# A change to a kernel

A Trainium2 kernel in raw Bass. Each change is traced through the code before it is run; then its result is given, and at the end why.

## The inputs

From the reference program:

~~~python
kernel_name = 'mk_adaln_d1_jaxref_r4_e0b12a'
_drawn_inputs = setup_inputs
def setup_inputs(seed: int=0):
    np.random.seed(seed)
    _w = jnp.asarray
    def _L0_attn_setup():
        import jax, jax.numpy as jnp
        import numpy as np
        key = jax.random.key(seed)
        k1, k2, k3 = jax.random.split(key, 3)
        N, S, D = (8, 512, 256)
        x = jax.random.normal(k1, (N, S, D), dtype=jnp.float32)
        std = np.sqrt(2.0 / D).astype(np.float32)
        w_lhs = jax.random.normal(k2, (1, 1, D), dtype=jnp.float32) * std
        w_rhs = jax.random.normal(k3, (1, 1, D), dtype=jnp.float32) * std
        return {'x': x, 'w_lhs': w_lhs, 'w_rhs': w_rhs}
    _L0_attn_in = _L0_attn_setup()
    def _L0_ffn_setup():
        import jax, jax.numpy as jnp
        import numpy as np
        HIDDEN = 256
        INTER = 1024
        key = jax.random.key(seed)
        k1, k2, k3, k4, k5 = jax.random.split(key, 5)
        hidden_states = jax.random.normal(k1, (4, 512, HIDDEN), dtype=jnp.float32)
        W1 = jax.random.normal(k2, (HIDDEN, INTER), dtype=jnp.float32) * (1.0 / np.sqrt(HIDDEN))
        b1 = jax.random.normal(k3, (INTER,), dtype=jnp.float32) * 0.02
        W2 = jax.random.normal(k4, (INTER, HIDDEN), dtype=jnp.float32) * (1.0 / np.sqrt(INTER))
        b2 = jax.random.normal(k5, (HIDDEN,), dtype=jnp.float32) * 0.02
        return {'hidden_states': hidden_states, 'W1': W1, 'b1': b1, 'W2': W2, 'b2': b2}
    _L0_ffn_in = _L0_ffn_setup()
    _L0_c = _w((lambda *s: np.random.randn(*s).astype(np.float32) * 0.05)(8, 256))
    _L0_wmod = _w((lambda *s: np.random.randn(*s).astype(np.float32) * 0.05)(256, 6 * 256) * 256 ** (-0.5))
    _d = {'L0_attn_x': _L0_attn_in['x'], 'L0_attn_w_lhs': _L0_attn_in['w_lhs'], 'L0_attn_w_rhs': _L0_attn_in['w_rhs'], 'L0_ffn_W1': _L0_ffn_in['W1'], 'L0_ffn_b1': _L0_ffn_in['b1'], 'L0_ffn_W2': _L0_ffn_in['W2'], 'L0_ffn_b2': _L0_ffn_in['b2'], 'L0_c': _L0_c, 'L0_wmod': _L0_wmod}
    _x0 = _d['L0_attn_x']
    _d['L0_attn_x'] = jax.random.normal(jax.random.fold_in(jax.random.key(seed), 1), (8, 1024, 256), dtype=_x0.dtype)
    del _x0
    return _d
def setup_inputs(seed=0):
    import zlib
    import numpy as np
    out = dict(_drawn_inputs(seed))
    spreads = {}
    factors = {'L0_attn_w_lhs': 8.0, 'L0_attn_w_rhs': 8.0, 'L0_ffn_b1': 8.0, 'L0_ffn_b2': 8.0}
    for name, (base, spread) in spreads.items():
        noise = np.random.default_rng([zlib.crc32(name.encode()), seed]).standard_normal(out[name].shape)
        drawn = base * np.exp(spread * noise) if base else spread * noise
        out[name] = jnp.asarray(drawn.astype(out[name].dtype))
    for name, factor in factors.items():
        out[name] = (out[name] * factor).astype(out[name].dtype)
    return out
~~~

## The kernel

This version passes the check below. Parts that the changes do not touch are left out, as marked.

~~~python
from contextlib import ExitStack
import concourse.bass as bass
from concourse import mybir
F32 = mybir.dt.float32
F32R = mybir.dt.float32r
ALU = mybir.AluOpType
ACT = mybir.ActivationFunctionType
AX = mybir.AxisListType
P = 128
EPS = 1e-5
BEFORE_STEPS = {
    "pe": """
        MA.0+ T0.0+ MF.1+ MF.0+ SA.0+ T0.1+
    """,
    "act": """
        MA.0+ T0.0+ T0.1+
    """,
    "dve": """
        L1.0+ SI.0+ N0.0+ L1.1+ T0.0+ N0.1+ T0.1+
    """,
    "pool": """
        L1.0+ N0.0+ L1.1+ N0.1+
    """,
    "sp": """
    """,
}
FIRST_STEPS = {
    "pe": """
        MF.2 MF.3 SC.0 SC.1 MD.0 SC.2 SC.3 SC.4 SC.5 MB.0 SC.6 SC.7 AU.0 AU.1 AV.0 WR.0 AV.1 MB.1 AV.2 AV.3 AV.4
        AV.5 AV.6 AV.7 TP.0
    """,
    "act": """
        WS.0 N1.0+ EU.0 EU.1 EU.2 EX.0 MC.0 EU.3 L1.0+ EX.1 EX.2 TH.0+ EX.3 N1.1+ EX.4 EX.5 RL.0+ EX.6 N2.0
        EX.7 TH.1+ RL.1+ T2.0
    """,
    "dve": """
        MF.0 WQ.0 SC.0 SC.1 L1.0+ SC.2 GA.0 SC.3 BH.0+ SC.4 SC.5 SU.0 SU.1 SC.6 SC.7 SU.2 SB.0 SB.1 SU.3 SB.2
        L1.1+ AV.0 SB.3 SB.4 AV.1 AV.2 BH.1+ SB.5 AV.3 TH.0+ SB.6 AV.4 SB.7 XG.0 AV.5 AV.6 TH.1+ AV.7 XG.1
        T2.0 VO.0
    """,
    "pool": """
        L1.0+ WS.0 XC.0 WQ.0 L1.1+ XC.1 XC.2 XC.3 L2.0 L2.1
    """,
    "sp": """
        GB.0 SH.0+ AM.0 XT.1+ RH.0+ SH.1+ RH.1+ X0.0+
    """,
}
SECOND_STEPS = {
    "pe": """
        SC.0 SC.1 F.0- SC.2 F.1- SC.3 F.2- SC.4 SC.5 G.0- F.3- F.4- SC.6 F.5- G.1- G.2- SC.7 F.6- G.3- F.7-
        G.4- G.5- G.6- G.7- F.8- F.9- F.10- G.8- F.11- AV.0 AV.1 F.12- F.13- G.9- AV.2 G.10- G.11- F.14- AV.3
        F.15- AV.4 AV.5 G.12- G.13- AV.6 AV.7 G.14- G.15-
    """,
    "act": """
        N2.1- VN.0 F.0- F.1- V.0 F.2- VN.1 F.3- T2.1- F.4- N1.0+ F.5- F.6- V.1 F.7- L1.0+ MP.0 F.8- F.9- EX.0
        SM.0 EX.1 SM.1 F.10- EX.2 F.11- N1.1+ EX.3 SM.2 TH.0+ F.12- MP.1 SM.3 F.13- EX.4 SM.4 EX.5 SM.5 TH.1+
        N2.0 EX.6 SM.6 EX.7 SM.7 F.14- F.15- MC.0 RL.0+ RL.1+ T2.0
    """,
    "dve": """
        SC.0 XG.2- B2.1- SC.1 XG.3- VL.0 SC.2 SC.3 ST.0 V.0 QT.0 SC.4 ST.1 VL.1 L1.0+ SC.5 ST.2 ST.3 T2.1-
        SC.6 SC.7 QT.1 MX.0 V.1 BH.0+ VP.0+ OUT.0- SB.0 SB.1 L1.1+ SB.2 SM.0 SM.1 SB.3 MX.1 MX.2 AV.0 AV.1
        SM.2 BH.1+ AV.2 XG.0 SB.4 SB.5 SM.3 TH.0+ SM.4 AV.3 SB.6 SM.5 AV.4 SB.7 B2.0 AV.5 SM.6 TH.1+ SM.7 AV.6
        AV.7 XG.1 OUT.1- T2.0
    """,
    "pool": """
        F.0- F.1- F.2- F.3- L1.0+ XC.0 F.4- XC.1 F.5- F.6- F.7- F.8- XC.2 F.9- L1.1+ F.10- F.11- L2.0 F.12-
# ... lines 67 to 73 left out
STEPS = {
# ... lines 75 to 99 left out
LAST_STEPS = {
# ... lines 101 to 124 left out
AFTER_STEPS = {
# ... lines 126 to 142 left out
class Phase:
    def __init__(self, orders, which, turn_base):
        suffixes = {"-": "prev", "+": "next"}
        self.steps = {}
        for engine, order in orders.items():
            self.steps[engine] = []
            for step in order.split():
                if suffixes.get(step[-1], "this") in which:
                    kind, number = step.rstrip("+-").split(".")
                    self.steps[engine].append((kind, int(number)))
        self.has = which
        self.turn_base = turn_base
        self.turns = [step for step in self.steps["dve"] if step[0] in ("TH", "T2")]
    def turn(self, b, kind, n):
        return self.turn_base(b) + self.turns.index((kind, n))
def phases(NB):
    made = {}
    def add(name, which, turn_base, steps):
        made[name] = Phase(steps, which, turn_base)
        return len(made[name].turns)
# ... lines 163 to 170 left out
def block_kernel(nc, x, w_lhs, w_rhs, W1, b1, W2, b2, cT, wmod, out):
    NB, ROWS, D = x.shape
    FF = W1.shape[1]
    T = ROWS // P
    DK = D // P
    FT = FF // P
    HR = ROWS // 2
    HT = T // 2
    QP = 32
    Q = P // QP
    RING = 3
    VW = D + 2
    VP = D + 4
    assert T == 8 and DK == 2 and FT == 8 and HR == 512 and NB >= 4
    NF = 2 * FT
    first_col = [P * j for j in range(T)]
    first_col[3], first_col[7] = 2 * P, 6 * P
    QCOLS = [(0, 1, 2), (1, 2, 3), (2, 3), (0, 3)]
    UPPER, TURNS = 26, 6
    PACKED = [0, 3, 6, 8]
    MAX_ORDER = [3, 0, 1, 2]
    PH = phases(NB)
    x_rows = x.rearrange("b (h t p) d -> b h p t d", p=P, h=2)
    out_rows = out.rearrange("b (h t p) d -> b h p t d", p=P, h=2)
    mod_rows = nc.dram_tensor("mod_rows", [NB, 4, D], F32, kind="Internal").ap()
    score_blocks = nc.dram_tensor("score_blocks", [2, P, Q * 2 * P], F32, kind="Internal").ap()
    quarter_blocks = nc.dram_tensor("quarter_blocks", [2, P, Q * TURNS * QP], F32, kind="Internal").ap()
    max_rows = nc.dram_tensor("max_rows", [2, P, HT], F32, kind="Internal").ap()
    block_rows = nc.dram_tensor("block_rows", [P, D * HT], F32, kind="Internal").ap()
    with ExitStack() as ctx:
        sb = lambda name, shape, dt=F32: ctx.enter_context(nc.sbuf_tensor(name, shape, dt))
        psum = lambda name, shape: ctx.enter_context(nc.psum_tensor(name, shape, F32))
        sem = lambda name: ctx.enter_context(nc.semaphore(name))
        ident = sb("ident", [P, P])
        W1hi, W1lo = sb("W1hi", [P, DK, FF], F32R), sb("W1lo", [P, DK, FF], F32R)
        W2hi, W2lo = sb("W2hi", [P, FT, D], F32R), sb("W2lo", [P, FT, D], F32R)
# ... lines 207 to 210 left out
        attn_mod, gb_b2, gb_all = sb("attn_mod", [P, 2, D]), sb("gb_b2", [P, D]), sb("gb_all", [P, D])
        S = sb("S", [P, T, ROWS])
# ... lines 213 to 219 left out
        with nc.sbuf_tensor("W1_sb", [P, DK, FF], F32) as W1_sb, nc.sbuf_tensor("W2_sb", [P, FT, D], F32) as W2_sb:
            pass
        with nc.sbuf_tensor("stage", [P, 2, Q, HT, 2, QP], F32) as stage, \
                nc.sbuf_tensor("stage_lr", [P, T, P], F32) as stage_lr, nc.sbuf_tensor("soft", [P, RING, T, P], F32) as soft:
            stage_q = [q.rearrange("p a b -> p (a b)")[:, 0:Q * TURNS * QP] for q in (soft[:, RING - 1], stage_lr[:])]
        Phi, Plo = sb("Phi", [P, RING, T, P], F32R), sb("Plo", [P, RING, T, P], F32R)
        with nc.sbuf_tensor("L_first", [P, DK, ROWS], F32) as L_first, nc.sbuf_tensor("R_first", [P, DK, ROWS], F32) as R_first:
# ... lines 227 to 229 left out
        with nc.sbuf_tensor("V_unsplit", [P, T, 2 * VP], F32) as V_unsplit:
            V_first = V_unsplit[:, :, VP:VP + VW]
        V = sb("V", [P, T, 2 * VP], F32R)
        sb("behind_V", [P, 96])
        x_cur = sb("x_cur", [P, T, D])
        x_mlp = sb("x_mlp", [P, T, D])
        ln_v, ln_t = sb("ln_v", [P, HT, D]), sb("ln_t", [P, HT, D])
# ... lines 237 to 245 left out
        mv2, nm2, rs2 = sb("mv2", [P, T, 2]), sb("nm2", [P, T]), sb("rs2", [P, T])
# ... lines 247 to 265 left out
        col = [psum("col0", [P, HR]), psum("col1", [P, HR])]
# ... lines 267 to 282 left out
        scale_mod_in, shift_mod_in, gb_b2_in, gb_in = sem("scale_mod_in"), sem("shift_mod_in"), sem("gb_b2_in"), sem("gb_in")
# ... lines 284 to 287 left out
        modT_mm, mod_mm, mod_step = sem("modT_mm"), sem("mod_mm"), sem("mod_step")
# ... lines 289 to 301 left out
        blocks_done, blocks_stored, turned, feat_mod = sem("blocks_done"), sem("blocks_stored"), sem("turned"), sem("feat_mod")
# ... lines 303 to 305 left out
        xc_done, xg_done = sem("xc_done"), sem("xg_done")
        ln1_stats, ln1_mv, ln1_eps, ln1_rstd, ln1_done = sem("ln1_stats"), sem("ln1_mv"), sem("ln1_eps"), sem("ln1_rstd"), sem("ln1_done")
        ln1_power, ln2_power = sem("ln1_power"), sem("ln2_power")
        ln2_eps, ln2_rstd, ln2_done = sem("ln2_eps"), sem("ln2_rstd"), sem("ln2_done")
# ... lines 310 to 317 left out
        def wait(eng, semaphore, value):
            if not (isinstance(value, int) and value <= 0):
                eng.wait_ge(semaphore, value)
        def wait_apart(eng, semaphore, value):
            eng.wait_ge(semaphore, value)
            eng.sem_inc(passed, 1)
        def over_batches(eng, part):
            part(-1, PH["before"])
            part(0, PH["first"])
            part(1, PH["second"])
            with eng.Fori(2, NB - 1) as b:
                part(b, PH["middle"])
            part(NB - 1, PH["last"])
            part(NB, PH["after"])
        block = ctx.enter_context(nc.Block())
        @block.sync
        def _(sp):
# ... lines 335 to 351 left out
            def store_blocks(turn):
                sp.wait_ge(blocks_done, turn + 1)
                sp.dma_start(block_rows, blocks[:]).then_inc(blocks_stored, 16)
            def load_turned(turn, without_dma):
                sp.wait_ge(blocks_stored, 16 * (turn - without_dma) + 16)
                for q in range(Q):
                    cols = slice(q * DK * P, (q + 1) * DK * P)
                    sp.dma_start(blocks[q * QP:(q + 1) * QP, :].rearrange("a (i f) -> a i f", i=Q),
                                 block_rows[:, cols].rearrange("(i a) f -> a i f", a=QP)).then_inc(turned, 16)
            def part(b, ph):
                f = b - 1
                for kind, n in ph.steps["sp"]:
# ... lines 364 to 410 left out
                    elif kind == "XT":
                        if n == 1 and ph is not PH["first"]:
                            sp.wait_ge(v_ln, HT * (2 * b + 1))
                        else:
                            sp.wait_ge(blocks_done, ph.turn(b, "TH", 0) + 1 if n == 1 else ph.turn(b, "T2", 1) + 1)
                        sp.dma_start(ln_t[:], x_rows[b + 1, n]).then_inc(ln1_in, 16)
                    elif kind == "X1":
                        sp.wait_ge(xg_done, T // 2 * b)
                        sp.dma_start(x_cur[:, HT:T, :], x_rows[b, 1]).then_inc(x_in[1], 16)
                    elif kind == "X0":
                        sp.wait_ge(xg_done, T // 2 * b + 2)
                        if ph is PH["first"]:
                            sp.wait_ge(ln2_done, 1)
                        sp.dma_start(x_cur[:, 0:HT, :], x_rows[b + 1, 0]).then_inc(x_in[0], 16)
                    elif kind == "O0":
                        sp.wait_ge(out_done, 4 * f + 2)
                        sp.dma_start(out_rows[f, 0], x_mlp[:, 0:HT, :]).then_inc(stored[0], 16)
                    elif kind == "OT":
                        sp.wait_ge(tile_out if n < HT - 1 else last_out, n + 1 if n < HT - 1 else 1)
                        sp.dma_start(out_rows[f, 1][:, n, :], x_mlp[:, HT + n, :]).then_inc(stored[1], 16)
                    elif kind == "O1":
                        if ph is PH["after"]:
# ... lines 433 to 435 left out
                        sp.dma_start(out_rows[f, 1][:, 2 * n:2 * n + 2, :],
                                     x_mlp[:, HT + 2 * n:HT + 2 * n + 2, :]).then_inc(stored[1], 16)
            part(0, PH["first"])
            part(1, PH["second"])
# ... lines 440 to 446 left out
        def _(pe):
            def wmod_part(kk, m, start, width):
                staged, at = (wmod_a, m * D) if m < 2 else (wmod_b, (m - 2) * D)
                return staged[:, kk, at + start:at + start + width]
            def keep_busy(count):
                for _ in range(count):
                    nc.tensor.matmul(score[0][:, 0:P], ident[:], ident[:], start=True, stop=True)
            def modulation_by_feature(part, modT):
                for k in range(DK):
                    for kk in range(DK):
                        last = nc.tensor.matmul(modT[:, k * NB:(k + 1) * NB], wmod_part(kk, part, k * P, P), siluT[:, kk, :],
                                                start=(kk == 0), stop=(kk == DK - 1))
                return last
            def part(b, ph):
                f = b - 1
                def second_layer(i):
# ... lines 463 to 465 left out
                    if i == 0:
                        pe.wait_ge(xg_done, T // 2 * f + T // 2)
                    elif it == 0 and apart:
                        pe.wait_ge(av_read, T * NB)
# ... lines 470 to 484 left out
                for kind, n in ph.steps["pe"]:
# ... lines 486 to 542 left out
                        if it == 0:
                            pe.wait_ge(feat_done, DK * (ph.turn_base(b) + half))
                        pe.wait_ge(col_read, NF * f + n + 1)
                        tile, cols = slice(it * P, (it + 1) * P), slice(half * HR, (half + 1) * HR)
                        for kk in range(DK):
                            nc.tensor.matmul(col[n % 2][:], W1hi[:, kk, tile], h2hi[:, kk, cols], start=(kk == 0), stop=False)
                            nc.tensor.matmul(col[n % 2][:], W1hi[:, kk, tile], h2lo[:, kk, cols], start=False, stop=False)
                            last = nc.tensor.matmul(col[n % 2][:], W1lo[:, kk, tile], h2hi[:, kk, cols], start=False, stop=(kk == DK - 1))
                        last.then_inc(col_done, 1)
                    elif kind == "G":
                        second_layer(n)
                    elif kind == "GT":
                        pe.wait_ge(hid_lo_done, NF * f + NF - 1)
                        pe.wait_ge(hid_hi_done, NF * f + NF)
                        for t in range(HT):
                            o, cols = last_acc[t], slice(t * P, (t + 1) * P)
                            for i in (NF - 2, NF - 1):
                                slot, it = i % RING, i % FT
                                nc.tensor.matmul(o, hid_hi[:, slot, cols], W2hi[:, it, :], start=False, stop=False, skip_group_check=True)
                                nc.tensor.matmul(o, hid_hi[:, slot, cols], W2lo[:, it, :], start=False, stop=False, skip_group_check=True)
                                if i == NF - 1 and t == 0:
                                    pe.wait_ge(last_lo_done, 1)
                                last = nc.tensor.matmul(o, hid_lo[:, slot, cols], W2hi[:, it, :], start=False, stop=(it == FT - 1), skip_group_check=True)
                            last.then_inc(tile_done, 1)
                    elif kind == "MA":
                        pe.wait_ge(pool_const, 2)
                        keep_busy(16)
                        pe.wait_ge(silu_step, 1)
                        pe.wait_ge(wmod_a_in, 16)
                        for at, m in enumerate((1, 0)):
                            last = modulation_by_feature(m, mod_a_ps[:, at * DK * NB:(at + 1) * DK * NB])
                            if at == 0:
                                keep_busy(1)
                        last.then_inc(modT_mm, 1)
                        keep_busy(1)
                    elif kind == "T0":
                        pe.wait_ge(v_first[n], HT)
                        if n == 1:
                            pe.wait_ge(modT_ready, 2)
                        for kk in range(DK):
                            for t in range(HT):
                                last = nc.tensor.transpose(featT_ps[n][kk][:, t * P:(t + 1) * P], V_first[:, n * HT + t, kk * P:(kk + 1) * P], ident[:])
                            last.then_inc(featT_done, 1)
                        if n == 0:
                            keep_busy(3)
                    elif kind == "SA":
                        pe.wait_ge(l_ready, DK)
                        pe.wait_ge(r_ready, DK)
                        for kk in range(DK):
                            nc.tensor.matmul(score[0][:, 0:HR], L_first[:, kk, 0:P], R_first[:, kk, 0:HR], start=(kk == 0), stop=(kk == DK - 1))
                    elif kind == "MF":
# ... lines 594 to 597 left out
                        if n == 3:
                            last.then_inc(modT_mm, 1)
                    elif kind == "MD":
                        pe.wait_ge(row_cols_ready, 1)
                        nc.tensor.transpose(by_batch_ps, row_cols, ident[:]).then_inc(mod_mm, 1)
                    elif kind == "WR":
                        pe.wait_ge(w_ready, 2)
# ... lines 605 to 610 left out
                    elif kind == "TP":
                        pe.wait_ge(ln2_done, 1)
                        for kk in range(DK):
                            for t in range(HT):
                                last = nc.tensor.transpose(first_turn[kk][:, t * P:(t + 1) * P], ln_t[:, t, kk * P:(kk + 1) * P], ident[:])
                            last.then_inc(featT_done if kk == 0 else blocks_done, 1)
                    elif kind == "AU":
                        if n == 0:
# ... lines 619 to 640 left out
                            nc.tensor.matmul(o, Phi[:, slot, t, :], V[:, t, 0:VW], start=(t == 0), stop=False)
                            nc.tensor.matmul(o[:, 0:D], Phi[:, slot, t, :], V[:, t, VP:VP + D], start=False, stop=False)
                        pe.wait_ge(plo_done, T * (b - 1) + n + 1)
                        for t in range(T):
                            last = nc.tensor.matmul(o, Plo[:, slot, t, :], V[:, t, VP:VP + VW], start=False, stop=(t == T - 1))
                        last.then_inc(av_done, 1)
            over_batches(pe, part)
        @block.scalar
        def _(act):
            act.wait_ge(c_in, 16)
            nc.scalar.activation(sig, cT_sb, ACT.Exp, scale=-1.0).then_inc(sig_step, 1)
            act.sem_inc(col_read, 2)
            def part(b, ph):
                f = b - 1
                for kind, n in ph.steps["act"]:
                    if kind == "F":
                        act.wait_ge(col_done, NF * f + n + 1)
                        if n >= 2:
                            act.wait_ge(hid_lo_done, NF * f + n - 1)
                        nc.scalar.activation(hid[:, n % 2, :], col[n % 2][:], ACT.Relu, bias=b1T[:, n % FT:n % FT + 1]).then_inc(col_read, 1)
                        act.wait_ge(col_read, NF * f + n + 3)
                        if n >= RING:
                            act.wait_ge(acc_done, NF * f + n - RING + 1)
                        nc.scalar.activation(hid_hi[:, n % RING, :], hid[:, n % 2, :], ACT.Copy).then_inc(hid_hi_done, 1)
                    elif kind in ("TH", "T2"):
                        mod = mod_a if kind == "TH" else mod_b
                        if kind == "TH":
                            act.wait_ge(mod_a_ready, b + 1)
                        else:
                            act.wait_ge(mod_b_ready, (b if n == 0 else f) + 1)
                        turn, cols = ph.turn(b, kind, n), slice(n * HR, (n + 1) * HR)
                        by_tensor = ph is PH["first"] and kind == "T2"
                        if not by_tensor:
                            act.wait_ge(turned, 16 * Q * (turn if ph is PH["first"] else turn - 1) + 16 * Q)
                        for kk in range(DK):
                            wait(act, feat_done, DK * turn + kk - 1)
                            rows, feature = featT[:, kk, :].rearrange("p (t i r) -> p t i r", t=HT, r=QP), by_feature[:, kk]
                            if by_tensor:
                                rows, feature = featT[:, kk, :], first_turn[kk]
                                act.wait_ge(featT_done if kk == 0 else blocks_done, 2 * DK + 1 if kk == 0 else turn + 1)
                            nc.scalar.activation(rows, feature, ACT.Identity, scale=mod[:, kk:kk + 1],
                                                 bias=mod[:, DK + kk:DK + kk + 1]).then_inc(feat_mod, 1)
                            act.wait_ge(feat_mod, DK * turn + kk + 1)
                            if kind == "TH":
                                if n == 0 and kk == 0:
                                    act.wait_ge(scores_done, T * b + T)
                                if ph is PH["first"] and n == 0 and kk == 0:
                                    act.wait_ge(roots_ready, 2)
                                nc.scalar.activation(Lhi[:, kk, cols], featT[:, kk, :], ACT.Copy, scale=root[:, kk:kk + 1])
                                nc.scalar.activation(Rhi[:, kk, cols], featT[:, kk, :], ACT.Copy, scale=root_r[:, kk:kk + 1]).then_inc(feat_hi, 1)
                            else:
                                nc.scalar.activation(h2hi[:, kk, cols], featT[:, kk, :], ACT.Copy).then_inc(feat_hi, 1)
                    elif kind == "MP":
                        act.wait_ge(scores_read, T * b + HT * (n + 1))
                        act.wait_ge(max_loaded, 16 * (2 * b + n - 1))
                        nc.scalar.activation(max_ps[:, n * HR:(n + 1) * HR].rearrange("p (a r) -> p a r", a=HT), max_in[n].rearrange("p (r a) -> p a r", a=HT), ACT.Copy).then_inc(max_done, 1)
                    elif kind == "RL":
                        cols = slice(n * HR, (n + 1) * HR)
                        for kk in range(DK):
                            act.wait_ge(feat_done, DK * ph.turn(b, "TH", n) + kk + 1)
                            nc.scalar.activation(Rlo[:, kk, cols], Llo[:, kk, cols].bitcast(F32), ACT.Copy, scale=sign_r[:, kk:kk + 1]).then_inc(right_lo, 1)
                    elif kind == "WS":
                        act.wait_ge(bias_in, 32)
                        act.wait_ge(w_in, 32)
                        nc.scalar.activation(W1hi[:], W1_sb[:], ACT.Copy).then_inc(w_hi_ready, 1)
                        nc.scalar.activation(W2hi[:], W2_sb[:], ACT.Copy).then_inc(w_hi_ready, 1)
                    elif kind == "L1" and n == 0:
                        nc.scalar.activation(mod_a[:], mod_cols[:, b + 1, 0:2 * DK], ACT.Copy).then_inc(mod_a_ready, 1)
                    elif kind == "MA":
                        act.wait_ge(modT_mm, 1)
                        modT = mod_a_ps.rearrange("p (n b) -> p b n", b=NB)
                        nc.scalar.activation(mod_cols[:, :, 0:DK], modT[:, :, 0:DK], ACT.Identity, bias=1.0).then_inc(modT_ready, 1)
# ... lines 713 to 731 left out
                    elif kind == "VN":
# ... lines 733 to 735 left out
                        for t in range(HT):
                            i = n * HT + t
                            nc.scalar.activation(ln_v[:, t, :], x_cur[:, i, :], ACT.Identity, scale=rs1[:, i:i + 1], bias=nb1[:, i:i + 1]).then_inc(v_mean, 1)
                    elif kind == "V":
                        act.wait_ge(v_ln, HT * (2 * b + n - 1))
# ... lines 741 to 767 left out
                    elif kind == "N2":
                        batch = b if n == 0 else f
                        if n == 1:
                            act.wait_ge(blocks_done, ph.turn_base(b))
                        elif "next" in ph.has:
                            act.wait_ge(blocks_done, ph.turn(b, "TH", 1) + 1)
                        else:
                            act.wait_ge(blocks_done, ph.turn(b, "T2", 1) + 1)
                        act.wait_ge(ln2_rstd, 2 * batch + n + 1)
                        for t in range(HT):
                            i = n * HT + t
                            last = nc.scalar.activation(ln_t[:, t, :], x_cur[:, i, :], ACT.Identity, scale=rs2[:, i:i + 1], bias=nb2[:, i:i + 1])
                        last.then_inc(ln2_done, 1)
            over_batches(act, part)
        @block.vector
        def _(dve):
            V_ = nc.vector
# ... lines 785 to 789 left out
            def silu():
                dve.wait_ge(sig_step, 1)
                V_.tensor_scalar(sig1, sig, 1.0, None, ALU.add).then_inc(sig_step, 1)
                dve.wait_ge(sig_step, 2)
                V_.reciprocal(sig2, sig1).then_inc(sig_step, 1)
                dve.wait_ge(sig_step, 3)
                V_.tensor_tensor(siluT, cT_sb, sig2, ALU.mult).then_inc(silu_step, 1)
            def modulation_by_feature(first, modT):
                modT = modT.rearrange("p (n b) -> p b n", b=NB)
                for n in range(2):
                    V_.tensor_scalar(mod_cols[:, :, (first + n) * DK:(first + n + 1) * DK], modT[:, :, n * DK:(n + 1) * DK],
                                     1.0 - n, None, ALU.add).then_inc(modT_ready, 1)
            def gates():
                g = mod_b_ps[:, 2 * DK * NB:4 * DK * NB].rearrange("p (m k b) -> p m k b", m=2, k=DK)
# ... lines 804 to 811 left out
                ga, gb = mags[:, 0, :, :], out[:, 2, :, :]
                V_.scalar_tensor_tensor(ga, signs[:, 0, :, :], -1.0, ga, ALU.add, ALU.mult).then_inc(mod_step, 1)
                V_.scalar_tensor_tensor(gb, signs[:, 1, :, :], -1.0, mags[:, 1, :, :], ALU.add, ALU.mult).then_inc(mod_step, 1)
                dve.wait_ge(mod_step, 6)
                mod = mod_cols[:].rearrange("p b (n k) -> p n k b", k=DK)
                V_.tensor_tensor(out[:, 0, :, :], mod[:, 0, :, :], ga, ALU.mult)
                V_.tensor_tensor(out[:, 1, :, :], mod[:, 1, :, :], ga, ALU.mult)
                V_.tensor_tensor(out[:, 3, :, :], gb, b2T[:].unsqueeze(2).broadcast_to([P, DK, NB]), ALU.mult).then_inc(row_cols_ready, 1)
            def part(b, ph):
                f = b - 1
                for kind, n in ph.steps["dve"]:
                    if kind == "SC":
                        if ph is PH["first"] and n == 7:
                            dve.wait_ge(modT_mm, 1)
                        dve.wait_ge(scores_done, T * b + n + 1)
                        if ph is PH["first"]:
# ... lines 828 to 844 left out
                    elif kind == "SU":
                        if n == 0:
                            dve.wait_ge(max_done, 1)
                        tile, most = S[:, 0:HT, n * P:(n + 1) * P], first_max[0][:, n * P:(n + 1) * P].unsqueeze(1)
                        V_.tensor_tensor(tile, tile, most.broadcast_to([P, HT, P]), ALU.subtract).then_inc(sub_upper, 1)
                    elif kind == "SB" and ph is PH["first"]:
                        if n == 0:
# ... lines 852 to 855 left out
                        tile, most = S[:, rows, n * P:(n + 1) * P], first_max[n // HT][:, n % HT * P:(n % HT + 1) * P].unsqueeze(1)
                        V_.tensor_tensor(tile, tile, most.broadcast_to(list(tile.shape)), ALU.subtract).then_inc(sub_done, 1)
                    elif kind == "SB":
                        tile, h, t = soft[:, n % RING, :, :], n // HT, n % HT
# ... lines 860 to 875 left out
                        if h == 0:
                            dve.wait_ge(scores_turned[n // 2], 16 * Q * b)
                            V_.tensor_tensor(by_quarter(tile[:, HT:T]), lower[:, n // 2, :, :, n % 2, :].rearrange("p u v r -> p v u r"),
                                             by_quarter(most.broadcast_to([P, HT, P])), ALU.subtract).then_inc(sub_done, 1)
                        else:
                            V_.tensor_tensor(tile[:, 0:HT], s_upper[:, :, t, :], most.broadcast_to([P, HT, P]), ALU.subtract).then_inc(sub_done, 1)
                    elif kind == "ST":
                        dve.wait_ge(scores_read, T * b + n + 1)
# ... lines 884 to 912 left out
                    elif kind == "AV":
# ... lines 914 to 923 left out
                        if ph is PH["first"]:
                            V_.tensor_tensor(x_cur[:, n, :], product, x_cur[:, n, :], ALU.add).then_inc(av_read, 1)
                        else:
                            V_.scalar_tensor_tensor(x_cur[:, n, :], product, inv_sum[:], x_cur[:, n, :], ALU.mult, ALU.add).then_inc(av_read, 1)
                        dve.wait_ge(av_read, e)
                        V_.bn_stats(stats[:, n % HT, :], x_cur[:, n, :]).then_inc(x2_stats, 1)
                        wait_apart(dve, x2_stats, e)
                        V_.bn_aggr(mv2[:, n, :], stats[:, n % HT, :]).then_inc(x2_mv, 1)
                    elif kind == "MF":
                        dve.wait_ge(modT_mm, 2)
                        dve.wait_ge(bias_in, 32)
                        modulation_by_feature(2, mod_b_ps)
# ... lines 936 to 954 left out
                    elif kind == "N0":
                        dve.wait_ge(ln1_rstd, n + 1)
                        for i in range(n * HT, n * HT + 2):
                            V_.tensor_scalar(V_first[:, i, 0:D], x_cur[:, i, :], nm1[:, i:i + 1], rs1[:, i:i + 1], ALU.add, ALU.mult).then_inc(v_first[n], 1)
                    elif kind == "T0":
                        cols = slice(n * HR, (n + 1) * HR)
                        if n == 0:
                            dve.wait_ge(modT_ready, 2)
                            dve.wait_ge(scale_in, 32)
                            V_.tensor_tensor(mod_r[:].rearrange("p (n k) -> p n k", k=DK), mod_cols[:, 0, 0:2 * DK].rearrange("p (n k) -> p n k", k=DK),
                                             wr[:].unsqueeze(1).broadcast_to([P, 2, DK]), ALU.mult).then_inc(mod_r_ready, 1)
                            dve.wait_ge(mod_r_ready, 1)
                        for kk in (1, 0):
# ... lines 968 to 970 left out
                            V_.tensor_scalar(R_first[:, kk, cols], featT_ps[n][kk], mod_r[:, kk:kk + 1], mod_r[:, DK + kk:DK + kk + 1],
                                             ALU.mult, ALU.add).then_inc(r_ready, 1)
                    elif kind == "V":
                        tiles = slice(n * HT, (n + 1) * HT)
                        dve.wait_ge(v_hi, 2 * b + n - 1)
                        V_.tensor_tensor(V[:, tiles, 0:D], ln_v[:], V[:, tiles, VP:VP + D].bitcast(F32), ALU.subtract).then_inc(v_done, 1)
                    elif kind in ("BH", "B2"):
# ... lines 978 to 980 left out
                        else:
                            turn = ph.turn(b, "T2", n)
                            dve.wait_ge(ln2_done, 2 * (b if n == 0 else f) + n + 1)
                        wait(dve, feat_mod, DK * turn)
                        chunks = ln_t[:].rearrange("p t (k q r) -> p k t q r", k=DK, r=QP)
                        V_.transpose(by_chunk[:, 0], chunks[:, 0])
                        V_.transpose(by_chunk[:, 1], chunks[:, 1]).then_inc(blocks_done, 1)
                    elif kind in ("TH", "T2"):
                        turn, cols = ph.turn(b, kind, n), slice(n * HR, (n + 1) * HR)
                        for kk in range(DK):
                            dve.wait_ge(feat_hi, DK * turn + kk + 1)
                            if kind == "TH":
                                V_.scalar_tensor_tensor(Llo[:, kk, cols], featT[:, kk, :], root[:, kk:kk + 1],
# ... lines 994 to 1001 left out
                    elif kind == "OT":
# ... lines 1003 to 1005 left out
                        dve.wait_ge(tile_mul, HT)
                        V_.tensor_tensor(x_mlp[:, T - 1, :], ln_v[:, HT - 1, :], x_mlp[:, T - 1, :], ALU.add).then_inc(last_out, 1)
                    elif kind == "OUT":
                        if n == 0:
                            dve.wait_ge(gb_in, 16 * b)
                            dve.wait_ge(xg_done, T // 2 * b)
                        for a in range(2):
                            if a == 0:
# ... lines 1014 to 1019 left out
                            dve.wait_ge(acc_mul, 4 * f + 2 * n + a + 1)
                            V_.tensor_tensor(x_mlp[:, tiles, :], acc[:, a, :, :], x_mlp[:, tiles, :], ALU.add).then_inc(out_done, 1)
                    elif kind == "VL":
                        if n == 0:
                            dve.wait_ge(scale_mod_in, 16 * (b + 1))
                        dve.wait_ge(v_mean, HT * (b + n))
                        V_.tensor_tensor(ln_v[:], ln_v[:], attn_mod[:, 0:1, :].broadcast_to([P, HT, D]), ALU.mult).then_inc(v_ln, HT)
                    elif kind == "WQ":
                        dve.wait_ge(scale_in, 32)
                        for m, w in enumerate((wl, wr)):
                            V_.tensor_scalar(w_sign[:, m, :], w[:], 0.0, 2.0, ALU.is_ge, ALU.mult).then_inc(w_step, 1)
                            V_.tensor_scalar(w_abs[:, m, :], w[:], -1.0, None, ALU.mult).then_inc(w_step, 1)
                        dve.wait_ge(w_step, 4)
                        for m, w in enumerate((wl, wr)):
                            V_.tensor_tensor(w_abs[:, m, :], w_abs[:, m, :], w[:], ALU.max).then_inc(w_abs_ready, 1)
                        V_.tensor_scalar(w_sign[:, 0, :], w_sign[:, 0, :], -1.0, None, ALU.add).then_inc(w_step, 1)
                        dve.wait_ge(w_step, 5)
                        V_.scalar_tensor_tensor(sign_r[:], w_sign[:, 1, :], -1.0, w_sign[:, 0, :], ALU.add, ALU.mult).then_inc(w_abs_ready, 1)
                    elif kind == "VP":
                        dve.wait_ge(ln1_done, 2 * b + 1)
                        dve.wait_ge(v_done, 2 * b)
                        dve.wait_ge(scale_mod_in, 16 * (b + 2))
                        V_.tensor_tensor(ln_v[:], ln_t[:], attn_mod[:, 0:1, :].broadcast_to([P, HT, D]), ALU.mult).then_inc(v_ln, HT)
                    elif kind == "VO":
                        for half in range(2):
                            V_.memset(V[:, :, half * VP + D:half * VP + D + 1].bitcast(F32), 1.0)
                            V_.memset(V[:, :, half * VP + D + 1:half * VP + VW].bitcast(F32), 0.0)
                    elif kind == "XG":
                        batch = b if n < 2 else f
                        if n in (0, 2):
                            wait(dve, stored[n // 2], 16 * batch if n == 0 else 32 * batch + 16)
                            dve.wait_ge(gb_b2_in, 16 * (batch + 1))
                        V_.tensor_tensor(x_mlp[:, 2 * n:2 * n + 2, :], x_cur[:, 2 * n:2 * n + 2, :],
                                        gb_b2[:].unsqueeze(1).broadcast_to([P, 2, D]), ALU.add).then_inc(xg_done, 1)
            over_batches(dve, part)
        @block.gpsimd
        def _(pool):
            G = nc.gpsimd
            G.memset(ident[:], 0.0).then_inc(pool_const, 1)
            pool.wait_ge(pool_const, 1)
            G.affine_select(out=ident[:], in_=ident[:], compare_op=ALU.not_equal, fill=1.0, base=0,
                            pattern=[[-1, P]], channel_multiplier=1).then_inc(pool_const, 1)
            pool.wait_ge(const_ready, 1)
            def statistics(mv, nm, rs, nb, h, eps_done, power_done, rstd_done, count):
                tiles = slice(h * HT, (h + 1) * HT)
                G.tensor_scalar(nm[:, tiles], mv[:, tiles, 0], -1.0, 0.0, ALU.mult, ALU.add)
                G.tensor_scalar(var_eps[:], mv[:, tiles, 1], 1.0, EPS, ALU.mult, ALU.add).then_inc(eps_done, 1)
                pool.wait_ge(eps_done, count)
                G.tensor_tensor(rs[:, tiles], var_eps[:], half_power[:], ALU.pow).then_inc(power_done, 1)
                pool.wait_ge(power_done, count)
                G.tensor_tensor(nb[:, tiles], nm[:, tiles], rs[:, tiles], ALU.mult).then_inc(rstd_done, 1)
            def part(b, ph):
                f = b - 1
                for kind, n in ph.steps["pool"]:
                    if kind == "F":
                        pool.wait_ge(hid_hi_done, NF * f + n + 1)
                        G.tensor_tensor(hid_lo[:, n % RING, :], hid[:, n % 2, :], hid_hi[:, n % RING, :].bitcast(F32),
                                        ALU.subtract).then_inc(hid_lo_done, 1)
                    elif kind == "OT":
                        for t in range(HT - 1):
                            pool.wait_ge(tile_mul, t + 1)
                            G.tensor_tensor(x_mlp[:, HT + t, :], ln_v[:, t, :], x_mlp[:, HT + t, :], ALU.add).then_inc(tile_out, 1)
                    elif kind == "L1":
                        if "prev" in ph.has:
                            wait_apart(pool, v_ln, HT * (2 * b + n - 1))
                        wait_apart(pool, ln1_mv, HT * (2 * b + 3 + n))
                        statistics(mv1, nm1, rs1, nb1, n, ln1_eps, ln1_power, ln1_rstd, 2 * b + 3 + n)
                    elif kind == "L2":
                        wait_apart(pool, x2_mv, T * b + HT * (n + 1))
                        statistics(mv2, nm2, rs2, nb2, n, ln2_eps, ln2_power, ln2_rstd, 2 * b + n + 1)
                    elif kind == "N0":
                        pool.wait_ge(ln1_rstd, n + 1)
                        for i in range(n * HT + 2, (n + 1) * HT):
                            G.tensor_scalar(V_first[:, i, 0:D], x_cur[:, i, :], nm1[:, i:i + 1], rs1[:, i:i + 1], ALU.add, ALU.mult).then_inc(v_first[n], 1)
                    elif kind == "WQ":
                        pool.wait_ge(w_abs_ready, 3)
                        G.tensor_tensor(w_root[:], w_abs[:], root_power[:], ALU.pow).then_inc(w_power, 1)
                        pool.wait_ge(w_power, 1)
                        G.tensor_tensor(root[:], w_root[:, 0, :], w_root[:, 1, :], ALU.mult).then_inc(roots_ready, 1)
                        pool.wait_ge(roots_ready, 1)
                        G.tensor_tensor(root_r[:], root[:], sign_r[:], ALU.mult).then_inc(roots_ready, 1)
                    elif kind == "WS":
                        for i, (lo, hi, both) in enumerate(((W1lo, W1hi, W1_sb[:]), (W2lo, W2hi, W2_sb[:]))):
                            pool.wait_ge(w_hi_ready, i + 1)
                            chunk = lo.shape[1] // 2
                            for c in range(0, lo.shape[1], chunk):
                                for half in range(2):
                                    cols = slice(half * lo.shape[2] // 2, (half + 1) * lo.shape[2] // 2)
                                    last = G.tensor_tensor(lo[:, c:c + chunk, cols], both[:, c:c + chunk, cols], hi[:, c:c + chunk, cols].bitcast(F32), ALU.subtract)
                            last.then_inc(w_ready, 1)
                    elif kind == "XC":
                        if n == 0:
                            pool.wait_ge(shift_mod_in, 16 * (b + 1))
                        pair = x_cur[:, 2 * n:2 * n + 2, :]
                        if ph is PH["first"]:
                            pool.wait_ge(v_first[n // 2], HT)
                        else:
                            if n == 0 and ph is not PH["second"]:
                                pool.wait_ge(x_in[0], 16 * (b + 1))
                            pool.wait_ge(v_ln, HT * (2 * b + n // 2 - 1))
                        G.tensor_tensor(pair, pair, attn_mod[:, 1:2, :].broadcast_to([P, 2, D]), ALU.add).then_inc(xc_done, 1)
            over_batches(pool, part)
def kernel(L0_attn_x, L0_attn_w_lhs, L0_attn_w_rhs, L0_ffn_W1, L0_ffn_b1, L0_ffn_W2, L0_ffn_b2, L0_c, L0_wmod):
    import numpy as np
    import concourse.bacc as bacc
    from concourse.bass_utils import run_bass_kernel_spmd
    def by_feature(v):
        return np.ascontiguousarray(np.asarray(v).reshape(-1, P).T)
    arrays = {
        "x": np.ascontiguousarray(L0_attn_x),
        "w_lhs": by_feature(L0_attn_w_lhs),
        "w_rhs": by_feature(L0_attn_w_rhs),
        "W1": np.ascontiguousarray(L0_ffn_W1),
        "b1": by_feature(L0_ffn_b1),
        "W2": np.ascontiguousarray(L0_ffn_W2),
        "b2": by_feature(L0_ffn_b2),
        "cT": np.ascontiguousarray(np.asarray(L0_c).T),
        "wmod": np.ascontiguousarray(L0_wmod),
    }
    nc = bacc.Bacc("TRN2", target_bir_lowering=False, num_devices=1)
    args = [nc.dram_tensor(name, a.shape, mybir.dt.from_np(a.dtype), kind="ExternalInput").ap() for name, a in arrays.items()]
    out = nc.dram_tensor("out", arrays["x"].shape, F32, kind="ExternalOutput").ap()
    block_kernel(nc, *args, out)
    result = run_bass_kernel_spmd(nc, [arrays], core_ids=[0])
    return result.results[0]["out"]
~~~

## The check

Each version is built for the chip and then run in the instruction-level simulator with its race detector on. The run must end, and the outputs must be finite and agree with the reference within bounds. A version can fail by a data race, a semaphore race, a deadlock, NaN or inf, wrong values, a read of memory that it has not written, or a refusal by the build. The simulator fills memory that was never written with NaN and refuses most reads of bytes that still belong to an earlier tile. The race detector takes semaphore waits and drains, with what follows from them, as order. Queue order serves between TensorE's matmuls and transposes, except in the row-tile case below; on another engine it does not order a compute instruction's write after an earlier compute instruction's read, whatever the distance. It also counts as data races, when nothing orders them, two engines on one PSUM bank and 32-partition quadrant, reads included; two matmuls from different row tiles of one tiling mode into one bank and quadrant; and two Pool instructions in which different Q7 cores both read or both write the same 16 partitions, the cores being counted from each operand's start partition. A wait on an engine's compute instruction covers its earlier compute instructions. Most reads of SBUF or PSUM bytes last written under another tensor's name are refused, padding included.

## Change 1, to the kernel above

~~~diff
--- before.py
+++ after.py
@@ -30,16 +30,16 @@
         AV.5 AV.6 AV.7 TP.0
     """,
     "act": """
-        WS.0 N1.0+ EU.0 EU.1 EU.2 EX.0 MC.0 EU.3 L1.0+ EX.1 EX.2 TH.0+ EX.3 N1.1+ EX.4 EX.5 RL.0+ EX.6 N2.0
-        EX.7 TH.1+ RL.1+ T2.0
+        WS.0 N1.0+ EU.0 EU.1 EU.2 EX.0 MC.0 EU.3 L1.0+ EX.1 EX.2 TH.0+ EX.3 N1.1+ EX.4 EX.5 RL.0+ EX.6 TK.0+
+        EX.7 TK.1+ RL.1+ T2.0
     """,
     "dve": """
         MF.0 WQ.0 SC.0 SC.1 L1.0+ SC.2 GA.0 SC.3 BH.0+ SC.4 SC.5 SU.0 SU.1 SC.6 SC.7 SU.2 SB.0 SB.1 SU.3 SB.2
-        L1.1+ AV.0 SB.3 SB.4 AV.1 AV.2 BH.1+ SB.5 AV.3 TH.0+ SB.6 AV.4 SB.7 XG.0 AV.5 AV.6 TH.1+ AV.7 XG.1
+        L1.1+ AV.0 SB.3 SB.4 AV.1 AV.2 BH.1+ SB.5 AV.3 TH.0+ SB.6 AV.4 SB.7 AV.5 TH.1+ AV.6 AV.7 XG.1
         T2.0 VO.0
     """,
     "pool": """
-        L1.0+ WS.0 XC.0 WQ.0 L1.1+ XC.1 XC.2 XC.3 L2.0 L2.1
+        L1.0+ WS.0 XC.0 WQ.0 L1.1+ XC.1 XC.2 XC.3 L2.0 N2.0 XG.0 L2.1
     """,
     "sp": """
         GB.0 SH.0+ AM.0 XT.1+ RH.0+ SH.1+ RH.1+ X0.0+
@@ -564,6 +564,11 @@
                                     pe.wait_ge(last_lo_done, 1)
                                 last = nc.tensor.matmul(o, hid_lo[:, slot, cols], W2hi[:, it, :], start=False, stop=(it == FT - 1), skip_group_check=True)
                             last.then_inc(tile_done, 1)
+                        mv, still = W2hi[:].rearrange("p i d -> p (i d)"), W1hi[:].rearrange("p k n -> p (k n)")
+                        for c in (4, 8, 16, 32, 64):
+                            moving = mv[:, 96:96 + 2 * D].rearrange("p (n m c) -> p n m c", m=2, c=c)[:, :, 0, :]
+                            for _ in range(6):
+                                nc.tensor.matmul(col[0][:, 0:D].rearrange("p (n c) -> p n c", c=c), still[:, 96:96 + P], moving, start=True, stop=True)
                     elif kind == "MA":
                         pe.wait_ge(pool_const, 2)
                         keep_busy(16)
@@ -662,7 +667,10 @@
                         if n >= RING:
                             act.wait_ge(acc_done, NF * f + n - RING + 1)
                         nc.scalar.activation(hid_hi[:, n % RING, :], hid[:, n % 2, :], ACT.Copy).then_inc(hid_hi_done, 1)
-                    elif kind in ("TH", "T2"):
+                    elif kind in ("TH", "T2", "TK"):
+                        chunks = (n,) if kind == "TK" else range(DK)
+                        if kind == "TK":
+                            kind, n = "TH", 1
                         mod = mod_a if kind == "TH" else mod_b
                         if kind == "TH":
                             act.wait_ge(mod_a_ready, b + 1)
@@ -672,7 +680,7 @@
                         by_tensor = ph is PH["first"] and kind == "T2"
                         if not by_tensor:
                             act.wait_ge(turned, 16 * Q * (turn if ph is PH["first"] else turn - 1) + 16 * Q)
-                        for kk in range(DK):
+                        for kk in chunks:
                             wait(act, feat_done, DK * turn + kk - 1)
                             rows, feature = featT[:, kk, :].rearrange("p (t i r) -> p t i r", t=HT, r=QP), by_feature[:, kk]
                             if by_tensor:
@@ -1118,6 +1126,16 @@
                                 pool.wait_ge(x_in[0], 16 * (b + 1))
                             pool.wait_ge(v_ln, HT * (2 * b + n // 2 - 1))
                         G.tensor_tensor(pair, pair, attn_mod[:, 1:2, :].broadcast_to([P, 2, D]), ALU.add).then_inc(xc_done, 1)
+                    elif kind == "N2":
+                        pool.wait_ge(ln2_rstd, 1)
+                        pool.wait_ge(blocks_done, ph.turn(b, "TH", 1) + 1)
+                        for t in range(HT):
+                            last = G.tensor_scalar(ln_t[:, t, :], x_cur[:, t, :], nm2[:, t:t + 1], rs2[:, t:t + 1], ALU.add, ALU.mult)
+                        last.then_inc(ln2_done, 1)
+                    elif kind == "XG":
+                        pool.wait_ge(modT_mm, 2)
+                        pool.wait_ge(gb_b2_in, 16)
+                        G.tensor_tensor(x_mlp[:, 0:2, :], x_cur[:, 0:2, :], gb_b2[:].unsqueeze(1).broadcast_to([P, 2, D]), ALU.add).then_inc(xg_done, 1)
             over_batches(pool, part)
 def kernel(L0_attn_x, L0_attn_w_lhs, L0_attn_w_rhs, L0_ffn_W1, L0_ffn_b1, L0_ffn_W2, L0_ffn_b2, L0_c, L0_wmod):
     import numpy as np
~~~

### Trace

1. The hunks, in order.
 - Act, first batch: `N2.0` and `TH.1+` leave; `TK.0+` and `TK.1+` come in around `EX.7`.
 - Dve, first batch: `XG.0` leaves and `TH.1+` moves ahead of `AV.6`. `XG.1` stays.
 - Pool, first batch: `N2.0 XG.0` stand between `L2.0` and `L2.1`.
 - PE `GT`: 30 extra matmuls into `col[0]`, reading `W2hi` and `W1hi`.
 - Act branch: `TK` is mapped to `TH`, n = 1, one chunk each.
 - Pool branches: `N2` writes `ln_t` and increments `ln2_done`; `XG` writes `x_mlp[:, 0:2]` and increments `xg_done`.

2. PE extra matmuls, shapes. `mv` has 8*256 = 2048 columns and 96:608 is inside it. For c = 4, n = 512/8 = 64, so the moving operand is [128, 64, 4]; the output `col[0][:, 0:256]` is also 64 x 4. For c = 64 both are 4 x 64. `still[:, 96:224]` has 128 columns. Both operands are F32R in SBUF and the output is F32 in one PSUM bank. The start partition is 0 for all.

3. Does another engine still read `col[0]`? Its last reader is act `F.14`. `GT` has waited for `hid_hi_done` at NF*f + 16, which is incremented by the Copy of `F.15`, later on act. That copy itself waits for `col_read` NF*f + 18, which with the initial 2 covers all 16 reads. Is `last_acc` in `col[0]`? Its allocation is left out; `second_layer` gates its opening on `av_read`, a gate that belongs to attention banks, while `F` steps own `col`. Nothing printed places it there. The reads of the weights are only reads. This place closes on the `hid_hi_done` wait.

4. `TK` on act. The first-batch turns are `TH.0`, `TH.1`, `T2.0`, numbered 0, 1, 2 above the base. With base 0, `TK.0` waits `turned` >= 64*1 + 64 = 128, `feat_done` >= 1, increments `feat_mod` to 3 and waits for 3, then increments `feat_hi` to 3. `TK.1` waits `feat_done` >= 2, brings `feat_mod` to 4 and `feat_hi` to 4. These are the same numbers as the old loop, and the n == 0 branches stay untaken as before. `EX.7` between them touches none of these semaphores in printed lines (its body is left out).

5. Can dve `TH.1+` before `AV.6` deadlock? It needs `feat_hi` 4, after act `EX.7`. `EX.7` needs the subtracted scores, given by dve `SB.7`, which stands before `AV.5`. A ring slot would need an earlier tile, up to `AV.4`, which dve also has behind it. PE `AV.6` does not precede anything that act needs for `TK.1`. No cycle shows.

6. Pool `N2.0`: who writes its inputs? `L2.0` waits `x2_mv` >= 4, after dve `AV.0` to `AV.3` wrote `x_cur` tiles 0 to 3. `statistics` then writes `nm2`, `rs2`, `nb2`; the last increments `ln2_rstd` to 1, and `pool.wait_ge(ln2_rstd, 1)` covers the earlier Pool instructions. The formula (x - mean)*rstd equals the old scale and bias form. All operands are SBUF, legal for Pool.

7. Is `ln_t` free? The wait `blocks_done` >= 2 follows dve `BH.1+`, the reader of the normalised half. PE `TP.0` waits `ln2_done` 1, so it reads after the fourth tile is written. Act `N2.1-` later waits `blocks_done` at the second base, which includes `TP`'s increment. The second `ln2_done` increment therefore follows the first. This part holds.

8. Pool `XG.0`: `x_mlp[:, 0:2]` may share staging with the modulation weights; `modT_mm` >= 2 is waited for on pool, as dve did in `MF.0`. `gb_b2_in` >= 16 is waited for on pool. `x_cur` tiles 0 and 1 were finished before `x2_mv` 4. The new instruction itself is ordered with its inputs.

9. Which waits left dve with `XG.0`? The dve branch has them under `if n in (0, 2)`: `wait(dve, stored[0], 0)`, which is skipped, and `dve.wait_ge(gb_b2_in, 16 * (batch + 1))`, i.e. 16. `XG.1` has n = 1, so it takes no wait and issues directly a `tensor_tensor` that reads `gb_b2`. Before the change its order after the `gb_b2` DMA came from `XG.0` on the same engine. Now the only first-batch wait on `gb_b2_in` in print is on Pool.

10. Does another path carry that order to dve? Pool's later outputs would be `xg_done` and `L2.1`'s `ln2_rstd`; dve waits for neither before `XG.1`. `ln2_done` comes from `N2.0`, ahead of the `gb_b2_in` wait. Dve `AV.7` follows PE and act work, none of which prints a wait on `gb_b2_in`. The waits on `shift_mod_in` and `scale_mod_in` belong to other DMAs; whether their completion covers `gb_b2` too is left open here. The first lines of `AV` and several sp steps are left out and could help. On the printed lines, no wait on `gb_b2_in` is carried to dve before the read in `XG.1`.

11. Does `xg_done` stay unambiguous? Sp `X0.0+` waits for 0 + 2 and then overwrites `x_cur[:, 0:4]`. Formerly the second increment could only be `XG.1`. Now pool `XG.0`, dve `XG.1` and dve `XG.2-` can reach it. `XG.2-` waits for `stored[1]` and `gb_b2_in`, and dve `SC.0` waits for PE scores; PE passed `TP.0` on `ln2_done` 1, which does not cover pool `XG.0`. So `XG.1` and `XG.2-` could meet the 2 while Pool still reads `x_cur[:, 0:2]`. The extra sp wait `ln2_done` 1 covers `N2.0` only. This is a second weakness, of the semaphore kind, at a later point than `XG.1`'s read.

12. Weighing. The matmuls, the `TK` split and pool `N2.0` close on their waits. The removed `gb_b2_in` wait likely leaves `XG.1` reading a DMA destination with no order on every schedule, met at the end of the first batch. The mixed increments of `xg_done` rank behind it, because they need `XG.2-` to overtake. The forecast is a data race on `gb_b2`, with an unseen wait as the main way out.

Verdict before the run: it fails with a data race (chance of passing: 24 in 100).

### Result

The version failed with a semaphore race.

~~~text
SemaphoreRace: DVE (I-4399) increments semaphore 172:xg_done from 2 to 3 and is not ordered after SP (I-88)'s wait for it >= 2, which can be met by Pool (I-5476) (incremented it to 1) and also by this update: on hardware the wait may pass after either.
~~~

## Trying a fix

Step 11 found this fault: I-4399 is dve `XG.2-` (2 to 3), I-88 sp's `X0.0+` wait, I-5476 pool `XG.0`. Dve must wait for `xg_done` 1 before `XG.1`; that also carries Pool's `gb_b2_in` wait.

~~~diff
--- before.py
+++ after.py
@@ -1058,4 +1058,6 @@
                             wait(dve, stored[n // 2], 16 * batch if n == 0 else 32 * batch + 16)
                             dve.wait_ge(gb_b2_in, 16 * (batch + 1))
+                        if ph is PH["first"]:
+                            dve.wait_ge(xg_done, 1)
                         V_.tensor_tensor(x_mlp[:, 2 * n:2 * n + 2, :], x_cur[:, 2 * n:2 * n + 2, :],
                                         gb_b2[:].unsqueeze(1).broadcast_to([P, 2, D]), ALU.add).then_inc(xg_done, 1)
~~~

In the first batch dve has only `XG.1`, so Pool alone can meet the wait for 1. `XG.1` then makes 2, and `XG.2-` makes 3 after both counted increments. The totals stay the same. Pool `XG.0` needs `AV.3`, `BH.1+`, `MF.3` and the `gb_b2` load, none of them behind `XG.1` in print, so no deadlock shows. A fault hidden behind the first, in left-out lines or the extra `GT` matmuls, is the remaining risk. Chance of passing: 86 in 100.

The patched version passed the check.

The run confirms that one dve wait for `xg_done` 1 cures the reported race; the patched version was not run on a chip. That wait would also order step 9's read, but no run shows that read unordered. "Dve must wait" before `XG.1` is too strong: a dve wait for 2 before `XG.2-` would answer the message. `XG.1` gives up its overlap with Pool's `XG.0`.

## Why change 1 failed

A wait for at least a count is safe from an increment that it did not count when that increment is ordered after the wait, or after the increments that the wait counted. `XG.2-` had neither order. The printed chain that would have covered Pool's `XG.0`, through `L2.1` and `ln2_done`, reaches dve at `B2.1-`, one step too late. In the kernel before the change, dve's queue put both counted increments ahead of `XG.2-`. A chip could be harmed (not run): the Trainium skill's overview says that engines are unsynchronized, and SP's DMA overwrites `x_cur[:, 0:HT, :]`, which Pool may still be reading.

The trace in hindsight. Step 12 went wrong by ranking the `xg_done` fault second "because they need `XG.2-` to overtake". The check asks whether an order is proved, so the timing of an overtaking does not make the fault weaker. Dve's order `XG.1 T2.0 VO.0`, then `SC.0 XG.2- B2.1-`, in which no printed wait before `XG.2-` covers Pool's `XG.0`, was enough to make a semaphore race the first forecast.

Steps 9 and 10 put the `gb_b2` read first, and step 12 called it without order "on every schedule". The run reported no data race, though `XG.1` had executed before the increment by `XG.2-` that was reported, which speaks against that claim. That claim was stronger than the evidence allowed. In the patched version the wait for `xg_done` brings Pool's `gb_b2_in` wait to dve as well.

To carry over. When one of several increments of a shared counting semaphore moves to another engine, take each wait on it and list every increment that the wait does not count. Check that each is ordered after the wait, or after all the increments that the wait counts. An increment with neither order that could also meet the wait in place of a counted one fails this check, however unlikely the timing.
